# A change to a kernel

A Trainium2 kernel in raw Bass. Each change is traced through the code before it is run; then its result is given, and at the end why.

## The inputs

The reference program's inputs, by name, type and shape:

~~~text
x: float32 [16, 128, 256]
ctx_2048: float32 [16, 128, 256]
g_xattn: float32 [1]
g_ffn: float32 [1]
L0_xattn_gamma: float32 []
L0_ffn_gate_w: float32 [256, 768]
L0_ffn_up_w: float32 [256, 768]
L0_ffn_down_w: float32 [768, 256]
L0_ffn_gate_scale: float32 [768]
L0_ffn_up_scale: float32 [768]
L0_ffn_down_scale: float32 [256]
~~~

## The kernel

This version passes the check below. Parts that the changes do not touch are left out, as marked.

~~~python
import concourse.bass as bass
from concourse import mybir
from contextlib import ExitStack
NB = 16
D = 128
L = 256
NH = 8
DH = D // NH
P = 128
LT = L // P
NG = 4
PAR = 2
FILLS = LT * NG
LEAD = 15
ASIDE = 1
RING = 8
STEP = "stssttttssPTststst"
ROWS = 4
SLOTW = 32
CH = 4
NCH = NB // CH
TOK = CH * P
I = 768
IT = I // P
HT = L // P
WD = 2
EPS = 1e-5
E4M3_MIN_EXP = 2.0 ** -6
E4M3_MAGIC = 1.5 * 2.0 ** 20
HALF = HT * I // 2
HALF_BINADES = (1, 2, 4, 5, 6, 8)
HALF_ROUNDED = (2, 3, 5, 6, 7, 8)
# ... lines 33 to 36 left out
        at = {"s": FILLS * b + LEAD, "t": FILLS * b, "T": b + 1, "P": b - 1}
# ... lines 38 to 43 left out
    table, held = {}, {}
    for at, (kind, n) in enumerate(order):
        bank = at % RING
# ... lines 47 to 53 left out
        held[bank] = kind, n
    return table, held
def build(nc, x, ctx, g_xattn, g_ffn, gamma, gate_w, up_w, down_w, gate_scale, up_scale, down_scale, out):
    f32, f32r, bf16, f16, u32 = (mybir.dt.float32, mybir.dt.float32r, mybir.dt.bfloat16,
                                 mybir.dt.float16, mybir.dt.uint32)
    ALU = mybir.AluOpType
    ACT = mybir.ActivationFunctionType
    AX = mybir.AxisListType
    es = ExitStack()
    with es:
        def sb(name, shape, dt=f32):
            return es.enter_context(nc.sbuf_tensor(name, shape, dt))
        def sem(name):
            return es.enter_context(nc.semaphore(name))
        def sems(name, n):
            return [sem(f"{name}{j}") for j in range(n)]
        u_scr = nc.dram_tensor("u_scr", (NB, NH, SLOTW, L), f32, kind="Internal").ap()
        r_scr = nc.dram_tensor("r_scr", (NB, NH, L), f32, kind="Internal").ap()
        ident = sb("ident", [P, P])
        ident_b = sb("ident_b", [P, P], bf16)
        ones_b = sb("ones_b", [P, P], bf16)
        mask = sb("mask", [P, PAR])
        pick = sb("pick", [P, PAR])
        sel = sb("sel", [P, PAR, P], bf16)
        mhalf = sb("mhalf", [P, CH])
        x_sb = sb("x_sb", [P, NB, L])
        c_sb = sb("c_sb", [P, NB, L])
        km = sb("km", [P, 2, PAR, L])
        qn = sb("qn", [P, 2, L])
        qm = sb("qm", [P, 4, PAR, L])
        neg_max = sb("neg_max", [P, 2, FILLS * PAR, 2])
        nm_parts = sb("nm_parts", [P, LT, P], bf16)
        max_t = sb("max_t", [P, 2, L], bf16)
        p_t = sb("p_t", [P, 2, FILLS, PAR * L])
        v_t = sb("v_t", [P, 3, LT, NH, SLOTW])
        u_sb = sb("u_sb", [P, 2, PAR, L])
# ... lines 90 to 93 left out
        r_inv = sb("r_inv", [P, 2, CH * NH * L // P])
        stats = sb("stats", [P, NB, 6])
        mv = sb("mv", [P, NB, 2])
        veps = sb("veps", [P, NB])
        rstd = sb("rstd", [P, NB])
        stats2 = sb("stats2", [P, NB, 6])
        mv2 = sb("mv2", [P, NB, 2])
        veps2 = sb("veps2", [P, NB])
        rstd2 = sb("rstd2", [P, NB])
        neg_m2 = sb("neg_m2", [P, NB])
        shift2 = sb("shift2", [P, NB])
        xn2 = sb("xn2", [P, CH, L])
# ... lines 106 to 124 left out
        ps = es.enter_context(nc.psum_tensor("ps", [P, 8, 512], f32))
        PS_T, PS_Y = 4, 6
        PS_T0 = 0
        bank_of, last_use = bank_table()
        def gate_bank(n, m):
            return (2, 6)[m] if n == 0 else (0 if n % 2 else 2) + m
        GROUPS = ((0, 1), (1, 4), (4, 8), (8, 12), (12, 16))
        def group_of(b):
            return [n for n, (lo, hi) in enumerate(GROUPS) if lo <= b < hi][0]
# ... lines 134 to 137 left out
        w_in = sems("w_in", 3)
        consts = sem("consts")
        masks_ok = sem("masks_ok")
        sel_ok = sem("sel_ok")
        tanh_ok = sem("tanh_ok")
        coef_ok = sem("coef_ok")
        st1_ok = sem("st1_ok")
# ... lines 145 to 147 left out
        qn_ok = sem("qn_ok")
        qm_ok = sem("qm_ok")
        k_ok = sem("k_ok")
        s_ok = sems("s_ok", NG)
        max_ok = sem("max_ok")
        mx_hi = sem("mx_hi")
        mx_ok = sem("mx_ok")
        m_ok = sem("m_ok")
        mt_sb = sem("mt_sb")
        vt_sb = sem("vt_sb")
        st_ok = sems("st_ok", NG)
        exp_ok = sem("exp_ok")
# ... lines 160 to 167 left out
        rn_in = sems("rn_in", 2)
        att_ok = sem("att_ok")
        x1_ok = sem("x1_ok")
        w_and = sem("w_and")
        w_exp_ok = sem("w_exp_ok")
        w_sum = sem("w_sum")
        w_ok = sem("w_ok")
        st2_ok = sem("st2_ok")
        ag2_ok = sem("ag2_ok")
# ... lines 177 to 179 left out
        n2_ok = sem("n2_ok")
# ... lines 181 to 197 left out
        def _(sp):
            def load(src, dst, done, n):
                lo, hi = GROUPS[n]
                sp.dma_start(dst[:, lo:hi, :], src[lo:hi].rearrange("b p l -> p b l")).then_inc(done[n], 16)
            for n in range(2):
                load(x, x_sb, x_in, n)
# ... lines 204 to 218 left out
            def save_u(b):
                sp.wait_ge(u_ok, b + 1)
                for e in range(PAR):
                    dst = u_scr[b].rearrange("(g e) r q -> g e r q", e=PAR)[:, e]
                    sp.dma_start(dst, u_sb[:, b % 2, e, :]
                                 ).then_inc(u_out[b % 4], 16)
            def load_sums(c):
                for b in range(CH * c, CH * (c + 1)):
                    sp.wait_ge(u_out[b % 4], 32 * (b // 4 + 1))
                if c >= 2:
                    sp.wait_ge(inv_ok, c - 1)
                sp.dma_start(s_sp[:, c % 2, :], u_scr[CH * c:CH * (c + 1), :, 0, :].rearrange("b h q -> (b h) q")
                             ).then_inc(sum_in[c % 2], 16)
            def load_heads(c):
                if c >= 2:
                    sp.wait_ge(x1_ok, c - 1)
                for j in range(CH):
                    sp.dma_start(u_n[:, c % 2, j, :], u_scr[CH * c + j, :, 1:1 + DH, :]).then_inc(un_in[c % 2], 16)
            def save_reciprocals(c):
                sp.wait_ge(rec_ok, c + 1)
                sp.dma_start(r_scr[CH * c:CH * (c + 1)].rearrange("b h q -> (b h) q"), r_sp[:, c % 2, :]
                             ).then_inc(rec_out[c % 2], 16)
            def load_reciprocals(c):
                sp.wait_ge(rec_out[c % 2], 16 * (c // 2 + 1))
                for j in range(CH):
                    src = r_scr[CH * c + j].rearrange("h (a q) -> h a q", a=1).broadcast_to([NH, DH, L])
                    sp.dma_start(r_n[:, c % 2, j, :], src).then_inc(rn_in[c % 2], 16)
# ... lines 246 to 256 left out
            def store(c):
                if c < NCH - 2:
                    sp.wait_ge(o_ok, c + 1)
                for q in range(CH):
                    if c >= NCH - 2:
                        sp.wait_ge(last_ok, 1 if c < NCH - 1 else 2 + q // 2)
                    sp.dma_start(out[CH * c + q], o_sb[:, c % 2, L * q:L * (q + 1)]).then_inc(out_ok, 16)
# ... lines 264 to 267 left out
        def _(pool):
            nc.gpsimd.memset(ident[:], 0.0).then_inc(consts, 1)
            pool.wait_ge(consts, 1)
            nc.gpsimd.affine_select(out=ident[:], in_=ident[:], compare_op=ALU.not_equal, fill=1.0, base=0,
                                    pattern=[[-1, P]], channel_multiplier=1).then_inc(consts, 1)
            nc.gpsimd.memset(mhalf[:], -0.5).then_inc(consts, 1)
            nc.gpsimd.memset(ones_b[:], 1.0).then_inc(consts, 1)
            pool.wait_ge(consts, 4)
            nc.gpsimd.tensor_copy(ident_b[:], ident[:]).then_inc(consts, 1)
            def pow_group(n):
                lo, hi = GROUPS[n]
                pool.wait_ge(ag1_ok, hi)
                nc.gpsimd.tensor_scalar(veps[:, lo:hi], mv[:, lo:hi, 1], EPS, None, ALU.add).then_inc(v1_ok, 1)
                pool.wait_ge(v1_ok, n + 1)
                nc.gpsimd.tensor_tensor(rstd[:, lo:hi], veps[:, lo:hi], mhalf[:, 0:hi - lo], ALU.pow).then_inc(r1_ok, 1)
            def keys(b):
                pool.wait_ge(masks_ok, 1)
                pool.wait_ge(c_in[group_of(b)], 16)
                if b >= 2:
                    pool.wait_ge(max_ok, FILLS * (b - 1))
                for e in range(PAR):
                    nc.gpsimd.tensor_scalar(km[:, b % 2, e, :], c_sb[:, b, :], mask[:, e:e + 1], 1.0,
                                            ALU.mult, ALU.mult).then_inc(k_ok, 1)
            def queries(b):
                pool.wait_ge(r1_ok, group_of(b) + 1)
                if b >= 2:
                    pool.wait_ge(max_ok, FILLS * (b - 1))
                nc.gpsimd.tensor_scalar(qn[:, b % 2, :], x_sb[:, b, :], mv[:, b, 0:1], rstd[:, b:b + 1],
                                        ALU.subtract, ALU.mult).then_inc(qn_ok, 1)
                if b >= 4:
                    pool.wait_ge(exp_ok, FILLS * (b - 3))
                pool.wait_ge(qn_ok, b + 1)
                for e in range(PAR):
                    nc.gpsimd.tensor_scalar(qm[:, b % 4, e, :], qn[:, b % 2, :], mask[:, e:e + 1], 1.0,
                                            ALU.mult, ALU.mult).then_inc(qm_ok, 1)
            keys(0)
            pow_group(0)
            queries(0)
            keys(1)
            pow_group(1)
            queries(1)
            nc.gpsimd.memset(nm_parts[:], 0.0).then_inc(consts, 1)
            nc.gpsimd.memset(v_t[:].rearrange("p s t h c -> p (s t h c)"), 0.0).then_inc(consts, 1)
            pool.wait_ge(consts, 7)
            nc.gpsimd.memset(v_t[:].rearrange("p s t h c -> p (s t h) c")[:, :, 0:1], 1.0).then_inc(consts, 1)
            def rounded(k):
                m, part = k // 2, slice(HALF * (k % 2), HALF * (k % 2 + 1))
                raw, exp = w_all[:, m, part], w_exp[:, m, part]
                to = wd[:].rearrange("p t n -> p (t n)")[:, part] if m == WD else w_gu[:, m, part]
                pool.wait_ge(w_exp_ok, k + 1)
                nc.gpsimd.tensor_tensor(raw, raw, exp, ALU.add).then_inc(w_sum, 1)
                pool.wait_ge(w_sum, k + 1)
                nc.gpsimd.tensor_tensor(to, raw, exp, ALU.subtract).then_inc(w_ok, 1)
            def attention(c):
                pool.wait_ge(un_in[c % 2], 16 * CH * (c // 2 + 1))
                pool.wait_ge(rn_in[c % 2], 16 * CH * (c // 2 + 1))
                u, r = (a[:, c % 2].rearrange("p h l -> p (h l)") for a in (u_n, r_n))
                nc.gpsimd.tensor_tensor(u, u, r, ALU.mult).then_inc(att_ok, 1)
                pool.wait_ge(att_ok, c + 1)
                x1 = x_sb[:, CH * c:CH * (c + 1), :].rearrange("p h l -> p (h l)")
                nc.gpsimd.tensor_tensor(x1, u, x1, ALU.add).then_inc(x1_ok, 1)
            def rstd_chunk(c):
                pool.wait_ge(ag2_ok, CH * (c + 1))
                at = slice(CH * c, CH * (c + 1))
                nc.gpsimd.tensor_scalar(neg_m2[:, at], mv2[:, at, 0], -1.0, None, ALU.mult)
                nc.gpsimd.tensor_scalar(veps2[:, at], mv2[:, at, 1], EPS, None, ALU.add).then_inc(v2_ok, 1)
                pool.wait_ge(v2_ok, c + 1)
                nc.gpsimd.tensor_tensor(rstd2[:, at], veps2[:, at], mhalf[:], ALU.pow).then_inc(r2_ok, 1)
                pool.wait_ge(r2_ok, c + 1)
                nc.gpsimd.tensor_tensor(shift2[:, at], neg_m2[:, at], rstd2[:, at], ALU.mult).then_inc(sh2_ok, 1)
            def norm_apply_first():
                for t in range(CH):
                    q = t
                    nc.gpsimd.tensor_scalar(xn2[:, q, :], x_sb[:, t, :], mv2[:, t, 0:1], rstd2[:, t:t + 1],
                                            ALU.subtract, ALU.mult).then_inc(n2_ok, 1)
            for b in range(NB):
                if b + 2 < NB:
                    if b + 2 in (2, 4, 8, 12) and group_of(b + 2) > 1:
# ... lines 346 to 359 left out
            def result(c):
                pool.wait_ge(yo_ok, c + 1)
                x1 = x_sb[:, CH * c:CH * (c + 1), :].rearrange("p h l -> p (h l)")
                nc.gpsimd.tensor_tensor(o_sb[:, c % 2, :], yo[:, c % 2, :], x1, ALU.add).then_inc(o_ok, 1)
            for c in range(NCH):
                for it in range(IT):
                    if c == NCH - 1 and it == IT - 1:
                        break
                    n = IT * c + it
                    pool.wait_ge(fh_ok, n + 1)
                    nc.gpsimd.tensor_tensor(f_lo[:, it, :], fu[:, it % 2, :], f_hi[:, it, :].bitcast(f32),
                                            ALU.subtract).then_inc(fl_ok, 1)
                    if c == 0 and it == 4:
                        rstd_chunk(2)
# ... lines 374 to 380 left out
        def _(act):
            act.wait_ge(gates_in, 48)
            nc.scalar.activation(tanhs[:], gates[:, 0:2], ACT.Tanh).then_inc(tanh_ok, 1)
            def max_out(b):
                act.wait_ge(m_ok, b + 1)
                if b >= 2:
                    act.wait_ge(exp_ok, FILLS * (b - 1))
                nc.scalar.copy(max_t[:, b % 2, :], ps[:, bank_of["T", b][0], 0:L]).then_inc(mt_sb, 1)
            def v_out(b):
                act.wait_ge(consts, 8)
                if b >= 3:
                    act.wait_ge(pv_ok, b - 2)
                src = ps[:, bank_of["T", b][0], L:2 * L].rearrange("p (t h d) -> p t h d", t=LT, h=NH)
                nc.scalar.copy(v_t[:, b % 3, :, :, 1:1 + DH], src).then_inc(vt_sb, 1)
            def exps(b, i):
                n = FILLS * b + i
                act.wait_ge(st_ok[(n + ASIDE) % NG], n // NG + 1)
                if b >= 2 and i == 0:
                    act.wait_ge(pv_ok, b - 1)
                nc.scalar.activation(p_t[:, b % 2, i, :], ps[:, bank_of["t", n][0], :], ACT.Exp,
                                     scale=DH ** -0.5).then_inc(exp_ok, 1)
            def u_save(b):
                act.wait_ge(pv_ok, b + 1)
                if b >= 2:
                    act.wait_ge(u_out[(b - 2) % 4], 32 * ((b - 2) // 4 + 1))
                nc.scalar.copy(u_sb[:, b % 2].rearrange("p e q -> p (e q)"), ps[:, bank_of["P", b][0], :]).then_inc(u_ok, 1)
            def gate_tanh(n, it):
                act.wait_ge(gu_ok, n + 1)
                if n >= 2:
                    act.wait_ge(ga_ok, n - 1)
                nc.scalar.activation(th[:, it % 2, :], ps[:, gate_bank(n, 0), :], ACT.Tanh,
                                     scale=gs_half[:, it:it + 1]).then_inc(th_ok, 1)
            def fused_high(n, it):
                act.wait_ge(fu_ok, n + 1)
                nc.scalar.copy(f_hi[:, it, :], fu[:, it % 2, :]).then_inc(fh_ok, 1)
            def chunk_high(c):
                act.wait_ge(t_ok, c + 1)
                nc.scalar.copy(x_t[:, c, 0], ps[:, PS_T:PS_T + HT, :]).then_inc(hi_ok, 1)
            def norm_apply(c):
                act.wait_ge(sh2_ok, c + 1)
                act.wait_ge(t_ok, c)
                for q in range(CH):
                    t = CH * c + q
                    nc.scalar.activation(xn2[:, q, :], x_sb[:, t, :], ACT.Identity, bias=shift2[:, t:t + 1],
                                         scale=rstd2[:, t:t + 1]).then_inc(n2_ok, 1)
            max_out(0)
            v_out(0)
            for b in range(NB):
                for i in range(FILLS):
                    exps(b, i)
                    if i == 4 and b + 1 < NB:
                        max_out(b + 1)
                        v_out(b + 1)
                    if i == 4 and b > 0:
                        u_save(b - 1)
                    if i == 5 and b + 1 == NB:
                        act.wait_ge(coef_ok, 2)
                        gate_tanh(0, 0)
            for c in range(NCH):
# ... lines 440 to 452 left out
        def _(v):
            def stats_group(n):
                lo, hi = GROUPS[n]
                v.wait_ge(x_in[n], 16)
                for b in range(lo, hi):
                    nc.vector.bn_stats(stats[:, b, :], x_sb[:, b, :]).then_inc(st1_ok, 1)
                for b in range(lo, hi):
                    v.wait_ge(st1_ok, b + 1)
                    nc.vector.bn_aggr(mv[:, b, :], stats[:, b, :]).then_inc(ag1_ok, 1)
            def reduce_max(b, i):
                n = FILLS * b + i
                t, g = divmod(i, NG)
                v.wait_ge(s_ok[g], n // NG + 1)
                at = PAR * (NG * t + g)
                nc.vector.tensor_reduce(neg_max[:, b % 2, at:at + PAR, 0],
                                        ps[:, bank_of["s", n][0], :].rearrange("p (e l) -> p e l", e=PAR),
                                        axis=AX.X, op=ALU.max, negate=True).then_inc(max_ok, 1)
            def split_max(b):
                v.wait_ge(max_ok, FILLS * (b + 1))
                v.wait_ge(consts, 6)
                if b:
                    v.wait_ge(m_ok, b)
                parts = nm_parts[:].rearrange("p t (g r) -> p (t g) r", g=NG)
                high, low = (parts[:, :, r:ROWS:2] for r in range(2))
                pair = neg_max[:, b % 2].rearrange("p (m e) r -> p m e r", e=PAR)
                with nc.allow_low_precision(reason="the two bf16 parts add up to the float32 maximum"):
                    nc.vector.tensor_reduce(high, pair[:, :, :, 0:1], axis=AX.X, op=ALU.max).then_inc(mx_hi, 1)
                v.wait_ge(mx_hi, 2 * b + 1)
                nc.vector.tensor_reduce(pair[:, :, :, 1], parts[:, :, 0:ROWS].rearrange("p m (e r) -> p m e r", r=2)[:, :, :, 0:1],
                                        axis=AX.X, op=ALU.max, negate=True).then_inc(mx_hi, 1)
                v.wait_ge(mx_hi, 2 * b + 2)
                with nc.allow_low_precision(reason="the two bf16 parts add up to the float32 maximum"):
                    nc.vector.tensor_reduce(low, pair, axis=AX.X, op=ALU.add).then_inc(mx_ok, 1)
            def binades(k):
                m, part = k // 2, slice(HALF * (k % 2), HALF * (k % 2 + 1))
                raw, exp = w_all[:, m, part], w_exp[:, m, part]
                v.wait_ge(w_in[m], 16)
                nc.vector.tensor_scalar(exp.bitcast(u32), raw.bitcast(u32), 0x7F800000, None,
                                        ALU.bitwise_and).then_inc(w_and, 1)
                v.wait_ge(w_and, k + 1)
                nc.vector.tensor_scalar(exp, exp, E4M3_MIN_EXP, E4M3_MAGIC,
                                        ALU.max, ALU.mult).then_inc(w_exp_ok, 1)
            def reciprocals(c):
                v.wait_ge(sum_in[c % 2], 16 * (c // 2 + 1))
                nc.vector.reciprocal(r_inv[:, c % 2, :], s_sp[:, c % 2, :]).then_inc(inv_ok, 1)
                v.wait_ge(inv_ok, c + 1)
                if c >= 2:
                    v.wait_ge(rec_out[c % 2], 16 * (c // 2))
                nc.vector.tensor_scalar(r_sp[:, c % 2, :], r_inv[:, c % 2, :], c_att[:, 0:1], None,
                                        ALU.mult).then_inc(rec_ok, 1)
            def norm_chunk(c):
                v.wait_ge(x1_ok, c + 1)
                tiles = range(CH * c, CH * (c + 1))
                for t in tiles:
                    nc.vector.bn_stats(stats2[:, t, :], x_sb[:, t, :]).then_inc(st2_ok, 1)
                for t in tiles:
                    v.wait_ge(st2_ok, t + 1)
                    nc.vector.bn_aggr(mv2[:, t, :], stats2[:, t, :]).then_inc(ag2_ok, 1)
            def chunk_low(c, bank=PS_T):
                v.wait_ge(hi_ok, c + 1)
                nc.vector.tensor_tensor(x_t[:, c, 1], ps[:, bank:bank + HT, :], x_t[:, c, 0],
                                        ALU.subtract).then_inc(lo_ok, 1)
            v.wait_ge(consts, 4)
            nc.vector.tensor_reduce(mask[:], ident[:].rearrange("p (g e d) -> p e g d", g=NG, e=PAR),
                                    axis=AX.XY, op=ALU.add).then_inc(masks_ok, 1)
            pairs = ident[:].rearrange("p (g r) -> p g r", g=NG)
            for e in range(PAR):
                nc.vector.tensor_reduce(pick[:, e:e + 1], pairs[:, :, 2 * e:2 * e + 2], axis=AX.XY,
                                        op=ALU.add).then_inc(sel_ok, 1)
            v.wait_ge(sel_ok, 2)
            for e in range(PAR):
                nc.vector.tensor_scalar(sel[:, e, :], ones_b[:], pick[:, e:e + 1], None, ALU.mult).then_inc(sel_ok, 1)
            stats_group(0)
            stats_group(1)
            def between(b):
                if b == 0:
                    v.wait_ge(tanh_ok, 1)
                    nc.vector.tensor_tensor(c_att[:], tanhs[:, 0:1], gates[:, 2:3], ALU.mult).then_inc(coef_ok, 1)
                if b in (0, 3, 7):
                    stats_group({0: 2, 3: 3, 7: 4}[b])
                if b in HALF_BINADES:
                    binades(HALF_BINADES.index(b))
                if b in (7, 11, 15):
                    v.wait_ge(coef_ok, 1)
                    reciprocals((b - 7) // CH)
                if b == 9:
                    v.wait_ge(scales_in, 48)
                    nc.vector.tensor_scalar(ds_row[:], ds_row[:], tanhs[:, 1:2], None, ALU.mult)
                    nc.vector.tensor_scalar(gs_half[:], gs[:], 0.5, None, ALU.mult).then_inc(coef_ok, 1)
                    v.wait_ge(coef_ok, 2)
                    nc.vector.tensor_tensor(gus[:], gs_half[:], us[:], ALU.mult).then_inc(coef_ok, 1)
                if b == 12:
                    norm_chunk(0)
            for b in range(NB):
                for i in range(FILLS):
                    reduce_max(b, i)
                    if i == 0 and b > 1:
                        split_max(b - 1)
                    if i == 3 and b > 0:
                        between(b - 1)
                if b in (0, NB - 1):
                    split_max(b)
            between(NB - 1)
            v.wait_ge(t_ok, 1)
            nc.vector.tensor_copy(x_t[:, 0, 0], ps[:, PS_T0:PS_T0 + HT, :]).then_inc(hi_ok, 1)
            chunk_low(0, PS_T0)
            norm_chunk(1)
            v.wait_ge(coef_ok, 3)
            def scale_out(c):
                v.wait_ge(y_ok, c + 1)
                if c >= 2:
                    v.wait_ge(o_ok, c - 1)
                scale = ds_row[:].rearrange("p (a b l) -> p a b l", a=1, b=1).broadcast_to([P, 2, 2, L])
                nc.vector.tensor_tensor(yo[:, c % 2, :].rearrange("p (a b l) -> p a b l", a=2, b=2),
                                        ps[:, PS_Y:PS_Y + 2, :].rearrange("p a (b l) -> p a b l", b=2),
                                        scale, ALU.mult).then_inc(yo_ok, 1)
            for c in range(NCH):
                for it in range(IT):
                    n = IT * c + it
                    v.wait_ge(th_ok, n + 1)
                    nc.vector.scalar_tensor_tensor(ga[:, it % 2, :], th[:, it % 2, :], 1.0,
                                                   ps[:, gate_bank(n, 0), :], ALU.add, ALU.mult).then_inc(ga_ok, 1)
                    v.wait_ge(ga_ok, n + 1)
                    if n >= 2:
                        v.wait_ge(fl_ok, n - 1)
                    nc.vector.scalar_tensor_tensor(fu[:, it % 2, :], ps[:, gate_bank(n, 1), :],
                                                   gus[:, it:it + 1], ga[:, it % 2, :],
                                                   ALU.mult, ALU.mult).then_inc(fu_ok, 1)
                    if c == 0 and it == 4:
                        reciprocals(3)
                    if c > 0 and it == 1:
                        scale_out(c - 1)
                    if c == NCH - 1 and it == 3:
# ... lines 586 to 588 left out
                        nc.vector.tensor_tensor(o_sb[:, (c - 1) % 2, :], yo[:, (c - 1) % 2, :], x1,
                                                ALU.add).then_inc(last_ok, 1)
                    if it == 4 and c + 1 < NCH:
                        chunk_low(c + 1)
# ... lines 593 to 595 left out
            nc.vector.tensor_tensor(f_lo[:, IT - 1, :], fu[:, (IT - 1) % 2, :], f_hi[:, IT - 1, :].bitcast(f32),
                                    ALU.subtract).then_inc(fl_last, 1)
            v.wait_ge(o_ok, NCH - 2)
            last = (NCH - 1) % 2
            for n in range(2):
# ... lines 601 to 603 left out
                nc.vector.tensor_tensor(y.rearrange("p (b l) -> p b l", b=2),
                                        ps[:, PS_Y + n, :].rearrange("p (b l) -> p b l", b=2),
                                        ds_row[:].rearrange("p (b l) -> p b l", b=1).broadcast_to([P, 2, L]),
                                        ALU.mult).then_inc(yo_ok, 1)
                v.wait_ge(yo_ok, NCH + n)
                t = CH * (NCH - 1) + 2 * n
                nc.vector.tensor_tensor(o, y, x_sb[:, t:t + 2, :].rearrange("p h l -> p (h l)"),
                                        ALU.add).then_inc(last_ok, 1)
        @block.tensor
        def _(pe):
            def bank_free(held):
                if held is not None and held[0] == "s":
                    pe.wait_ge(max_ok, held[1] + 1)
                if held is not None and held[0] == "t":
                    pe.wait_ge(exp_ok, held[1] + 1)
                if held is not None and held[0] == "T":
                    pe.wait_ge(mt_sb, held[1] + 1)
                    pe.wait_ge(vt_sb, held[1] + 1)
                if held is not None and held[0] == "P":
                    pe.wait_ge(u_ok, held[1] + 1)
            def scores(n):
                if n >= FILLS * NB:
                    return
                b, i = divmod(n, FILLS)
                t, g = divmod(i, NG)
                if i == 0:
                    pe.wait_ge(k_ok, PAR * (b + 1))
                    pe.wait_ge(qn_ok, b + 1)
                bank, held = bank_of["s", n]
                bank_free(held)
                rows = slice(SLOTW * g, SLOTW * (g + 1))
                nc.tensor.matmul(ps[:, bank, :], qn[rows, b % 2, P * t:P * (t + 1)],
                                 km[rows, b % 2].rearrange("p e l -> p (e l)"), start=True, stop=True).then_inc(s_ok[g], 1)
            def scores_t(n):
                b, i = divmod(n, FILLS)
                t, g = i // NG, (i + ASIDE) % NG
                if i == 0:
                    pe.wait_ge(mt_sb, b + 1)
                    pe.wait_ge(qm_ok, PAR * (b + 1))
                bank, held = bank_of["t", n]
                bank_free(held)
                rows, head = slice(SLOTW * g, SLOTW * (g + 1)), slice(SLOTW * g, SLOTW * g + ROWS)
                nc.tensor.matmul(ps[:, bank, :], c_sb[rows, b, P * t:P * (t + 1)],
                                 qm[rows, b % 4].rearrange("p e l -> p (e l)"), start=True, stop=False)
                for e in range(PAR):
                    last = nc.tensor.matmul(ps[:, bank, L * e:L * (e + 1)], sel[head, e, :], max_t[head, b % 2, :],
                                            start=False, stop=(e == PAR - 1))
                last.then_inc(st_ok[g], 1)
            def turn(b):
                pe.wait_ge(mx_ok, b + 1)
                pe.wait_ge(c_in[group_of(b)], 16)
                bank, held = bank_of["T", b]
                bank_free(held)
                for t in range(LT):
                    nc.tensor.matmul(ps[:, bank, P * t:P * (t + 1)], nm_parts[:, t, :], ident_b[:],
                                     start=True, stop=True)
                for t in range(LT):
                    last = nc.tensor.transpose(ps[:, bank, L + P * t:L + P * (t + 1)], c_sb[:, b, P * t:P * (t + 1)],
                                               ident[:])
                last.then_inc(m_ok, 1)
            def weighted(b):
                pe.wait_ge(exp_ok, FILLS * (b + 1))
                pe.wait_ge(vt_sb, b + 1)
                bank, held = bank_of["P", b]
                bank_free(held)
                for e in range(PAR):
                    for t in range(LT):
                        for g in range(NG):
                            i = NG * t + (g - ASIDE) % NG
                            last = nc.tensor.matmul(ps[SLOTW * g:SLOTW * (g + 1), bank, L * e:L * (e + 1)],
                                                    v_t[:, b % 3, t, PAR * g + e, :],
                                                    p_t[:, b % 2, i, L * e:L * (e + 1)],
                                                    start=(t == 0), stop=(t == LT - 1))
                last.then_inc(pv_ok, 1)
            def transposes(c, bank=PS_T):
                pe.wait_ge(n2_ok, CH * (c + 1))
                for q in range(CH):
                    for ht in range(HT):
                        last = nc.tensor.transpose(ps[:, bank + ht, P * q:P * (q + 1)],
                                                   xn2[:, q, P * ht:P * (ht + 1)], ident[:])
                last.then_inc(t_ok, 1)
            def gate_up(c, it):
                n = IT * c + it
                if it == 0:
                    pe.wait_ge(lo_ok, c + 1)
                if n >= 2:
                    pe.wait_ge(fu_ok, n - 1)
                for m, w in enumerate((wg, wu)):
                    for j in range(2 * HT):
                        ht, part = j // 2, j % 2
                        last = nc.tensor.matmul(ps[:, gate_bank(n, m), :], w[:, ht, P * it:P * (it + 1)],
                                                x_t[:, c, part, ht, :], start=(j == 0), stop=(j == 2 * HT - 1))
                last.then_inc(gu_ok, 1)
            pe.wait_ge(consts, 5)
            for n in range(LEAD - 3):
                scores(n)
            turn(0)
            pe.wait_ge(sel_ok, 4)
            for n in range(LEAD - 3, LEAD):
                scores(n)
            for b in range(NB):
# ... lines 705 to 712 left out
                if b == NB - 1:
                    pe.wait_ge(w_ok, 6)
                    for half in range(2):
                        bank_free(last_use[gate_bank(0, half)])
# ... lines 717 to 730 left out
                if b == NB - 2:
                    pe.wait_ge(max_ok, FILLS * NB)
                    for bank in range(PS_T0, PS_T0 + HT):
                        bank_free(last_use[bank])
# ... lines 735 to 771 left out
_INS = ["x", "ctx_2048", "g_xattn", "g_ffn", "L0_xattn_gamma", "L0_ffn_gate_w", "L0_ffn_up_w", "L0_ffn_down_w",
        "L0_ffn_gate_scale", "L0_ffn_up_scale", "L0_ffn_down_scale"]
def kernel(**inputs):
# ... lines 775 to 780 left out
    for name in _INS:
# ... lines 782 to 785 left out
        args.append(nc.dram_tensor(f"in_{name}", a.shape, mybir.dt.from_np(a.dtype), kind="ExternalInput").ap())
    shape = (NB, D, L)
    result = nc.dram_tensor("out_x", shape, mybir.dt.float32, kind="ExternalOutput").ap()
# ... lines 789 to 792 left out
~~~

## The check

Each version is built for the chip and then run in the instruction-level simulator with its race detector on. The run must end, and the outputs must be finite and agree with the reference within bounds. A version can fail by a data race, a semaphore race, a deadlock, NaN or inf, wrong values, a read of memory that it has not written, or a refusal by the build. The simulator fills memory that was never written with NaN and refuses most reads of bytes that still belong to an earlier tile. The race detector takes semaphore waits and drains, with what follows from them, as order. Queue order serves between TensorE's matmuls and transposes, except in the row-tile case below; on another engine it does not order a compute instruction's write after an earlier compute instruction's read, whatever the distance. It also counts as data races, when nothing orders them, two engines on one PSUM bank and 32-partition quadrant, reads included; two matmuls from different row tiles of one tiling mode into one bank and quadrant; and two Pool instructions in which different Q7 cores both read or both write the same 16 partitions, the cores being counted from each operand's start partition. A wait on an engine's compute instruction covers its earlier compute instructions. Most reads of SBUF or PSUM bytes last written under another tensor's name are refused, padding included.

## Change 1, to the kernel above

~~~diff
--- before.py
+++ after.py
@@ -15,7 +15,6 @@
 ASIDE = 1
 RING = 8
 STEP = "stssttttssPTststst"
-ROWS = 4
 SLOTW = 32
 CH = 4
 NCH = NB // CH
@@ -70,20 +69,15 @@
         u_scr = nc.dram_tensor("u_scr", (NB, NH, SLOTW, L), f32, kind="Internal").ap()
         r_scr = nc.dram_tensor("r_scr", (NB, NH, L), f32, kind="Internal").ap()
         ident = sb("ident", [P, P])
-        ident_b = sb("ident_b", [P, P], bf16)
-        ones_b = sb("ones_b", [P, P], bf16)
         mask = sb("mask", [P, PAR])
-        pick = sb("pick", [P, PAR])
-        sel = sb("sel", [P, PAR, P], bf16)
+        one = sb("one", [P, PAR])
         mhalf = sb("mhalf", [P, CH])
         x_sb = sb("x_sb", [P, NB, L])
         c_sb = sb("c_sb", [P, NB, L])
-        km = sb("km", [P, 2, PAR, L])
-        qn = sb("qn", [P, 2, L])
-        qm = sb("qm", [P, 4, PAR, L])
-        neg_max = sb("neg_max", [P, 2, FILLS * PAR, 2])
-        nm_parts = sb("nm_parts", [P, LT, P], bf16)
-        max_t = sb("max_t", [P, 2, L], bf16)
+        km = sb("km", [P, 4, PAR, L])
+        qn = sb("qn", [P, 3, L])
+        qm = sb("qm", [P, 2, PAR, L])
+        nm = sb("nm", [P, 2, LT, P])
         p_t = sb("p_t", [P, 2, FILLS, PAR * L])
         v_t = sb("v_t", [P, 3, LT, NH, SLOTW])
         u_sb = sb("u_sb", [P, 2, PAR, L])
@@ -94,6 +88,7 @@
         r_inv = sb("r_inv", [P, 2, CH * NH * L // P])
         stats = sb("stats", [P, NB, 6])
         mv = sb("mv", [P, NB, 2])
+        neg_m = sb("neg_m", [P, NB])
         veps = sb("veps", [P, NB])
         rstd = sb("rstd", [P, NB])
         stats2 = sb("stats2", [P, NB, 6])
@@ -138,7 +133,7 @@
         w_in = sems("w_in", 3)
         consts = sem("consts")
         masks_ok = sem("masks_ok")
-        sel_ok = sem("sel_ok")
+        nm_ok = sem("nm_ok")
         tanh_ok = sem("tanh_ok")
         coef_ok = sem("coef_ok")
         st1_ok = sem("st1_ok")
@@ -150,10 +145,7 @@
         k_ok = sem("k_ok")
         s_ok = sems("s_ok", NG)
         max_ok = sem("max_ok")
-        mx_hi = sem("mx_hi")
-        mx_ok = sem("mx_ok")
         m_ok = sem("m_ok")
-        mt_sb = sem("mt_sb")
         vt_sb = sem("vt_sb")
         st_ok = sems("st_ok", NG)
         exp_ok = sem("exp_ok")
@@ -168,8 +160,8 @@
         rn_in = sems("rn_in", 2)
         att_ok = sem("att_ok")
         x1_ok = sem("x1_ok")
-        w_and = sem("w_and")
         w_exp_ok = sem("w_exp_ok")
+        w_mag = sem("w_mag")
         w_sum = sem("w_sum")
         w_ok = sem("w_ok")
         st2_ok = sem("st2_ok")
@@ -271,50 +263,44 @@
             nc.gpsimd.affine_select(out=ident[:], in_=ident[:], compare_op=ALU.not_equal, fill=1.0, base=0,
                                     pattern=[[-1, P]], channel_multiplier=1).then_inc(consts, 1)
             nc.gpsimd.memset(mhalf[:], -0.5).then_inc(consts, 1)
-            nc.gpsimd.memset(ones_b[:], 1.0).then_inc(consts, 1)
-            pool.wait_ge(consts, 4)
-            nc.gpsimd.tensor_copy(ident_b[:], ident[:]).then_inc(consts, 1)
+            pool.wait_ge(consts, 3)
             def pow_group(n):
                 lo, hi = GROUPS[n]
                 pool.wait_ge(ag1_ok, hi)
+                nc.gpsimd.tensor_scalar(neg_m[:, lo:hi], mv[:, lo:hi, 0], -1.0, None, ALU.mult)
                 nc.gpsimd.tensor_scalar(veps[:, lo:hi], mv[:, lo:hi, 1], EPS, None, ALU.add).then_inc(v1_ok, 1)
                 pool.wait_ge(v1_ok, n + 1)
                 nc.gpsimd.tensor_tensor(rstd[:, lo:hi], veps[:, lo:hi], mhalf[:, 0:hi - lo], ALU.pow).then_inc(r1_ok, 1)
             def keys(b):
-                pool.wait_ge(masks_ok, 1)
+                pool.wait_ge(masks_ok, 3)
                 pool.wait_ge(c_in[group_of(b)], 16)
-                if b >= 2:
-                    pool.wait_ge(max_ok, FILLS * (b - 1))
-                for e in range(PAR):
-                    nc.gpsimd.tensor_scalar(km[:, b % 2, e, :], c_sb[:, b, :], mask[:, e:e + 1], 1.0,
-                                            ALU.mult, ALU.mult).then_inc(k_ok, 1)
+                if b >= 4:
+                    pool.wait_ge(exp_ok, FILLS * (b - 3))
+                for s in range(PAR):
+                    nc.gpsimd.tensor_scalar(km[:, b % 4, s, :], c_sb[:, b, :], mask[:, 1 - s:2 - s], one[:, s:s + 1],
+                                            ALU.mult, ALU.add).then_inc(k_ok, 1)
             def queries(b):
                 pool.wait_ge(r1_ok, group_of(b) + 1)
-                if b >= 2:
-                    pool.wait_ge(max_ok, FILLS * (b - 1))
-                nc.gpsimd.tensor_scalar(qn[:, b % 2, :], x_sb[:, b, :], mv[:, b, 0:1], rstd[:, b:b + 1],
-                                        ALU.subtract, ALU.mult).then_inc(qn_ok, 1)
-                if b >= 4:
-                    pool.wait_ge(exp_ok, FILLS * (b - 3))
-                pool.wait_ge(qn_ok, b + 1)
-                for e in range(PAR):
-                    nc.gpsimd.tensor_scalar(qm[:, b % 4, e, :], qn[:, b % 2, :], mask[:, e:e + 1], 1.0,
-                                            ALU.mult, ALU.mult).then_inc(qm_ok, 1)
+                if b >= 3:
+                    pool.wait_ge(qm_ok, PAR * (b - 2))
+                nc.gpsimd.tensor_scalar(qn[:, b % 3, :], x_sb[:, b, :], neg_m[:, b:b + 1], rstd[:, b:b + 1],
+                                        ALU.add, ALU.mult).then_inc(qn_ok, 1)
             keys(0)
             pow_group(0)
             queries(0)
             keys(1)
             pow_group(1)
             queries(1)
-            nc.gpsimd.memset(nm_parts[:], 0.0).then_inc(consts, 1)
             nc.gpsimd.memset(v_t[:].rearrange("p s t h c -> p (s t h c)"), 0.0).then_inc(consts, 1)
-            pool.wait_ge(consts, 7)
+            pool.wait_ge(consts, 4)
             nc.gpsimd.memset(v_t[:].rearrange("p s t h c -> p (s t h) c")[:, :, 0:1], 1.0).then_inc(consts, 1)
             def rounded(k):
                 m, part = k // 2, slice(HALF * (k % 2), HALF * (k % 2 + 1))
                 raw, exp = w_all[:, m, part], w_exp[:, m, part]
                 to = wd[:].rearrange("p t n -> p (t n)")[:, part] if m == WD else w_gu[:, m, part]
                 pool.wait_ge(w_exp_ok, k + 1)
+                nc.gpsimd.tensor_scalar(exp, exp, E4M3_MIN_EXP, E4M3_MAGIC, ALU.max, ALU.mult).then_inc(w_mag, 1)
+                pool.wait_ge(w_mag, k + 1)
                 nc.gpsimd.tensor_tensor(raw, raw, exp, ALU.add).then_inc(w_sum, 1)
                 pool.wait_ge(w_sum, k + 1)
                 nc.gpsimd.tensor_tensor(to, raw, exp, ALU.subtract).then_inc(w_ok, 1)
@@ -338,8 +324,8 @@
             def norm_apply_first():
                 for t in range(CH):
                     q = t
-                    nc.gpsimd.tensor_scalar(xn2[:, q, :], x_sb[:, t, :], mv2[:, t, 0:1], rstd2[:, t:t + 1],
-                                            ALU.subtract, ALU.mult).then_inc(n2_ok, 1)
+                    nc.gpsimd.tensor_scalar(xn2[:, q, :], x_sb[:, t, :], neg_m2[:, t:t + 1], rstd2[:, t:t + 1],
+                                            ALU.add, ALU.mult).then_inc(n2_ok, 1)
             for b in range(NB):
                 if b + 2 < NB:
                     if b + 2 in (2, 4, 8, 12) and group_of(b + 2) > 1:
@@ -381,13 +367,9 @@
         def _(act):
             act.wait_ge(gates_in, 48)
             nc.scalar.activation(tanhs[:], gates[:, 0:2], ACT.Tanh).then_inc(tanh_ok, 1)
-            def max_out(b):
+            def v_out(b):
+                act.wait_ge(consts, 5)
                 act.wait_ge(m_ok, b + 1)
-                if b >= 2:
-                    act.wait_ge(exp_ok, FILLS * (b - 1))
-                nc.scalar.copy(max_t[:, b % 2, :], ps[:, bank_of["T", b][0], 0:L]).then_inc(mt_sb, 1)
-            def v_out(b):
-                act.wait_ge(consts, 8)
                 if b >= 3:
                     act.wait_ge(pv_ok, b - 2)
                 src = ps[:, bank_of["T", b][0], L:2 * L].rearrange("p (t h d) -> p t h d", t=LT, h=NH)
@@ -423,13 +405,11 @@
                     t = CH * c + q
                     nc.scalar.activation(xn2[:, q, :], x_sb[:, t, :], ACT.Identity, bias=shift2[:, t:t + 1],
                                          scale=rstd2[:, t:t + 1]).then_inc(n2_ok, 1)
-            max_out(0)
             v_out(0)
             for b in range(NB):
                 for i in range(FILLS):
                     exps(b, i)
                     if i == 4 and b + 1 < NB:
-                        max_out(b + 1)
                         v_out(b + 1)
                     if i == 4 and b > 0:
                         u_save(b - 1)
@@ -463,35 +443,27 @@
                 n = FILLS * b + i
                 t, g = divmod(i, NG)
                 v.wait_ge(s_ok[g], n // NG + 1)
-                at = PAR * (NG * t + g)
-                nc.vector.tensor_reduce(neg_max[:, b % 2, at:at + PAR, 0],
+                if b >= 2:
+                    v.wait_ge(m_ok, b - 1)
+                to = nm[:, b % 2, t, :].rearrange("p (g s r) -> p g s r", g=NG, s=PAR)
+                nc.vector.tensor_reduce(to[:, g, :, 0],
                                         ps[:, bank_of["s", n][0], :].rearrange("p (e l) -> p e l", e=PAR),
                                         axis=AX.X, op=ALU.max, negate=True).then_inc(max_ok, 1)
-            def split_max(b):
-                v.wait_ge(max_ok, FILLS * (b + 1))
-                v.wait_ge(consts, 6)
-                if b:
-                    v.wait_ge(m_ok, b)
-                parts = nm_parts[:].rearrange("p t (g r) -> p (t g) r", g=NG)
-                high, low = (parts[:, :, r:ROWS:2] for r in range(2))
-                pair = neg_max[:, b % 2].rearrange("p (m e) r -> p m e r", e=PAR)
-                with nc.allow_low_precision(reason="the two bf16 parts add up to the float32 maximum"):
-                    nc.vector.tensor_reduce(high, pair[:, :, :, 0:1], axis=AX.X, op=ALU.max).then_inc(mx_hi, 1)
-                v.wait_ge(mx_hi, 2 * b + 1)
-                nc.vector.tensor_reduce(pair[:, :, :, 1], parts[:, :, 0:ROWS].rearrange("p m (e r) -> p m e r", r=2)[:, :, :, 0:1],
-                                        axis=AX.X, op=ALU.max, negate=True).then_inc(mx_hi, 1)
-                v.wait_ge(mx_hi, 2 * b + 2)
-                with nc.allow_low_precision(reason="the two bf16 parts add up to the float32 maximum"):
-                    nc.vector.tensor_reduce(low, pair, axis=AX.X, op=ALU.add).then_inc(mx_ok, 1)
+            def shifted_queries(b):
+                v.wait_ge(m_ok, b + 1)
+                v.wait_ge(qn_ok, b + 1)
+                if b >= 2:
+                    v.wait_ge(exp_ok, FILLS * (b - 1))
+                for e in range(PAR):
+                    nc.vector.scalar_tensor_tensor(qm[:, b % 2, e, :], ps[:, bank_of["T", b][0], 0:L],
+                                                   mask[:, 1 - e:2 - e], qn[:, b % 3, :],
+                                                   ALU.mult, ALU.add).then_inc(qm_ok, 1)
             def binades(k):
                 m, part = k // 2, slice(HALF * (k % 2), HALF * (k % 2 + 1))
                 raw, exp = w_all[:, m, part], w_exp[:, m, part]
                 v.wait_ge(w_in[m], 16)
                 nc.vector.tensor_scalar(exp.bitcast(u32), raw.bitcast(u32), 0x7F800000, None,
-                                        ALU.bitwise_and).then_inc(w_and, 1)
-                v.wait_ge(w_and, k + 1)
-                nc.vector.tensor_scalar(exp, exp, E4M3_MIN_EXP, E4M3_MAGIC,
-                                        ALU.max, ALU.mult).then_inc(w_exp_ok, 1)
+                                        ALU.bitwise_and).then_inc(w_exp_ok, 1)
             def reciprocals(c):
                 v.wait_ge(sum_in[c % 2], 16 * (c // 2 + 1))
                 nc.vector.reciprocal(r_inv[:, c % 2, :], s_sp[:, c % 2, :]).then_inc(inv_ok, 1)
@@ -512,16 +484,14 @@
                 v.wait_ge(hi_ok, c + 1)
                 nc.vector.tensor_tensor(x_t[:, c, 1], ps[:, bank:bank + HT, :], x_t[:, c, 0],
                                         ALU.subtract).then_inc(lo_ok, 1)
-            v.wait_ge(consts, 4)
+            nc.vector.memset(nm[:].rearrange("p s t c -> p (s t c)"), 0.0).then_inc(nm_ok, 1)
+            v.wait_ge(consts, 2)
             nc.vector.tensor_reduce(mask[:], ident[:].rearrange("p (g e d) -> p e g d", g=NG, e=PAR),
                                     axis=AX.XY, op=ALU.add).then_inc(masks_ok, 1)
-            pairs = ident[:].rearrange("p (g r) -> p g r", g=NG)
-            for e in range(PAR):
-                nc.vector.tensor_reduce(pick[:, e:e + 1], pairs[:, :, 2 * e:2 * e + 2], axis=AX.XY,
-                                        op=ALU.add).then_inc(sel_ok, 1)
-            v.wait_ge(sel_ok, 2)
-            for e in range(PAR):
-                nc.vector.tensor_scalar(sel[:, e, :], ones_b[:], pick[:, e:e + 1], None, ALU.mult).then_inc(sel_ok, 1)
+            firsts = ident[:].rearrange("p (g s r) -> p g s r", g=NG, s=PAR)
+            for s in range(PAR):
+                nc.vector.tensor_reduce(one[:, s:s + 1], firsts[:, :, s, 0:1], axis=AX.XY,
+                                        op=ALU.add).then_inc(masks_ok, 1)
             stats_group(0)
             stats_group(1)
             def between(b):
@@ -543,15 +513,14 @@
                     nc.vector.tensor_tensor(gus[:], gs_half[:], us[:], ALU.mult).then_inc(coef_ok, 1)
                 if b == 12:
                     norm_chunk(0)
+            v.wait_ge(nm_ok, 1)
             for b in range(NB):
                 for i in range(FILLS):
                     reduce_max(b, i)
-                    if i == 0 and b > 1:
-                        split_max(b - 1)
                     if i == 3 and b > 0:
                         between(b - 1)
-                if b in (0, NB - 1):
-                    split_max(b)
+                        shifted_queries(b - 1)
+            shifted_queries(NB - 1)
             between(NB - 1)
             v.wait_ge(t_ok, 1)
             nc.vector.tensor_copy(x_t[:, 0, 0], ps[:, PS_T0:PS_T0 + HT, :]).then_inc(hi_ok, 1)
@@ -617,7 +586,7 @@
                 if held is not None and held[0] == "t":
                     pe.wait_ge(exp_ok, held[1] + 1)
                 if held is not None and held[0] == "T":
-                    pe.wait_ge(mt_sb, held[1] + 1)
+                    pe.wait_ge(qm_ok, PAR * (held[1] + 1))
                     pe.wait_ge(vt_sb, held[1] + 1)
                 if held is not None and held[0] == "P":
                     pe.wait_ge(u_ok, held[1] + 1)
@@ -632,31 +601,27 @@
                 bank, held = bank_of["s", n]
                 bank_free(held)
                 rows = slice(SLOTW * g, SLOTW * (g + 1))
-                nc.tensor.matmul(ps[:, bank, :], qn[rows, b % 2, P * t:P * (t + 1)],
-                                 km[rows, b % 2].rearrange("p e l -> p (e l)"), start=True, stop=True).then_inc(s_ok[g], 1)
+                nc.tensor.matmul(ps[:, bank, :], qn[rows, b % 3, P * t:P * (t + 1)],
+                                 km[rows, b % 4].rearrange("p e l -> p (e l)"), start=True, stop=True).then_inc(s_ok[g], 1)
             def scores_t(n):
                 b, i = divmod(n, FILLS)
                 t, g = i // NG, (i + ASIDE) % NG
                 if i == 0:
-                    pe.wait_ge(mt_sb, b + 1)
                     pe.wait_ge(qm_ok, PAR * (b + 1))
                 bank, held = bank_of["t", n]
                 bank_free(held)
-                rows, head = slice(SLOTW * g, SLOTW * (g + 1)), slice(SLOTW * g, SLOTW * g + ROWS)
-                nc.tensor.matmul(ps[:, bank, :], c_sb[rows, b, P * t:P * (t + 1)],
-                                 qm[rows, b % 4].rearrange("p e l -> p (e l)"), start=True, stop=False)
+                rows = slice(SLOTW * g, SLOTW * (g + 1))
                 for e in range(PAR):
-                    last = nc.tensor.matmul(ps[:, bank, L * e:L * (e + 1)], sel[head, e, :], max_t[head, b % 2, :],
-                                            start=False, stop=(e == PAR - 1))
+                    last = nc.tensor.matmul(ps[:, bank, L * e:L * (e + 1)], km[rows, b % 4, 1 - e, P * t:P * (t + 1)],
+                                            qm[rows, b % 2, e, :], start=True, stop=True)
                 last.then_inc(st_ok[g], 1)
             def turn(b):
-                pe.wait_ge(mx_ok, b + 1)
+                pe.wait_ge(max_ok, FILLS * (b + 1))
                 pe.wait_ge(c_in[group_of(b)], 16)
                 bank, held = bank_of["T", b]
                 bank_free(held)
                 for t in range(LT):
-                    nc.tensor.matmul(ps[:, bank, P * t:P * (t + 1)], nm_parts[:, t, :], ident_b[:],
-                                     start=True, stop=True)
+                    nc.tensor.transpose(ps[:, bank, P * t:P * (t + 1)], nm[:, b % 2, t, :], ident[:])
                 for t in range(LT):
                     last = nc.tensor.transpose(ps[:, bank, L + P * t:L + P * (t + 1)], c_sb[:, b, P * t:P * (t + 1)],
                                                ident[:])
@@ -694,11 +659,10 @@
                         last = nc.tensor.matmul(ps[:, gate_bank(n, m), :], w[:, ht, P * it:P * (it + 1)],
                                                 x_t[:, c, part, ht, :], start=(j == 0), stop=(j == 2 * HT - 1))
                 last.then_inc(gu_ok, 1)
-            pe.wait_ge(consts, 5)
+            pe.wait_ge(consts, 2)
             for n in range(LEAD - 3):
                 scores(n)
             turn(0)
-            pe.wait_ge(sel_ok, 4)
             for n in range(LEAD - 3, LEAD):
                 scores(n)
             for b in range(NB):
~~~

### Trace

1. Hunks in diff order:
   - Constants and buffers: `ROWS`, `ident_b`, `ones_b`, `pick`, `sel`, `neg_max`, `nm_parts` and `max_t` go. `one`, `nm` and `neg_m` come. Rings become `km` 4, `qn` 3, `qm` 2.
   - Semaphores: `sel_ok`, `mx_hi`, `mx_ok`, `mt_sb` and `w_and` go. `nm_ok` and `w_mag` come.
   - Pool: `consts` renumbered to 5 in all; `keys`, `queries`, `rounded`, `norm_apply_first` and `pow_group` altered.
   - ACT: `max_out` removed, and `v_out` takes its `m_ok` wait.
   - DVE: `reduce_max` writes `nm`; `split_max` is replaced by `shifted_queries`, which reads the T bank; `binades` is shortened; `one` is built.
   - PE: T banks are freed on `qm_ok` and `vt_sb`; `scores`, `scores_t` and `turn` use the new operands; the first waits change.

2. Algebra of the new form. `mask[e]` selects rows 16e..16e+15 of each 32-row slot, and `one[s]` is 1 at row 32g+16s. `km[s] = c*mask[1-s] + one[s]`, so s=0 holds head 1's keys in rows 16–31, a 1 at row 0 and zeros in rows 1–15. A score is then q1·c1 + qn[row 0]. The negated maximum lands in `to[:, g, 0, 0]` and is transposed to row 32g. `qm[1] = T*mask[0] + qn` gives -(max+q0)+q0 = -max there. `scores_t` for e=1 uses `km` 1-e=0, giving q1·c1-max. e=0 mirrors this at row 16. The values are right up to fp32 rounding.

3. Constants. Memset, affine_select and the `mhalf` memset give `consts` 1, 2, 3. PE and DVE wait for 2 and need only `ident`. Can `mhalf`'s increment meet that wait early? A wait on an engine's compute instruction covers its earlier compute instructions, and these are on one Pool queue, so affine_select is covered. The later memsets give 4 and 5, and `v_out` waits for 5.

4. First writes. `nm` is zeroed whole, then `v.wait_ge(nm_ok, 1)` precedes the reductions. `one` and `mask` give `masks_ok` 3, which `keys` awaits. `neg_m` is issued before `veps`, whose `v1_ok` wait covers it; `neg_m2` is likewise covered by `v2_ok`. Every `qm` byte used is written by the two `scalar_tensor_tensor` instructions. The T bank's columns 0..255 are written on all partitions by the two transposes.

5. `km` reuse. `keys(4)` waits for `exp_ok` 8, so block 0's exponentials, its `scores_t` and its earlier `scores` are done. `keys(9)` waits for 48, through block 5. `keys(15)` waits for 96, through block 11. This closes the reuse.

6. `qn` reuse. `queries(3)` waits for `qm_ok` 2, so both of block 0's shifted writes are done. Those followed `m_ok` 1, after `turn(0)` waited for `max_ok` 8, so PE's score reads are finished too. `queries(9)` waits for 14 and `queries(15)` for 26, by the same chain. `qm` reuse: `shifted_queries(2)` waits for `exp_ok` 8, and b=15 waits for 112, through block 13. Both hold.

7. `nm` reuse. `reduce_max(2, i)` waits for `m_ok` 1, and b=15 for 14; each proves the transpose from the same half is complete.

8. Progress. `scores_t(8b)` needs `shifted_queries(b)` at DVE (b+1, i=3), which needs scores up to 8b+11. Before block b, PE has issued scores through 8b+14, and `turn(b)` too, so no cycle appears. At DVE (13,3), `between(12)` waits for `x1_ok` before `shifted_queries(12)`, while `queries(15)` wants `qm_ok` 26. Could Pool be stuck there before `attention(0)`? The Pool calls are left out, but formerly `queries(15)` waited for `max_ok` 112, unreachable from DVE (13,3), so in the passing version `attention(0)` had to precede it. That order is unchanged.

9. `rounded(k)` has its multiply on Pool in place; `w_mag` k+1 orders it before the add. `binades` is now one raw-bit operation. `rounded(5)` in Pool block 8 needs DVE (9,3), whose keys come from Pool block 7. No cycle.

10. Operand legality. `scalar_tensor_tensor` takes one PSUM tensor, one SBUF tensor and an SBUF pointer scalar, all starting at partition 0. The Trainium skill's "PSUM — Partial Sum Buffer" page allows a VectorE instruction one PSUM tensor input. `scores_t` now uses `start=True` on disjoint column halves with nothing accumulating afterwards, so clearing bits is harmless.

11. Who reads the T bank? Formerly `max_out` and `v_out` both ran on ACT. Now DVE reads `ps[:, bank_of["T", b][0], 0:L]` in `shifted_queries(b)`, while ACT reads `ps[:, bank_of["T", b][0], L:2 * L]` in `v_out(b)`. Same bank, all four quadrants, disjoint columns. Does anything separate them? DVE waits for `m_ok` b+1, `qn_ok` b+1 and `exp_ok` 8(b-1). ACT waits for `consts` 5, `m_ok` b+1 and `pv_ok` b-2. Neither waits for the other's `vt_sb` or `qm_ok`.

12. Indirect order at b=0. DVE reaches (1,3) after scores 0..11, all issued before `turn(0)`, and then passes on `m_ok` 1 and `qn_ok` 1. No PE wait for `vt_sb` precedes these. ACT passes on `m_ok` 1 and `consts` 5; `consts` carries only Pool memsets after `queries(1)`, and none of them depends on `qm_ok`. No path runs either way.

13. Middle trip b=8. `v_out(8)` sits after exps(7,4), which implies only `shifted_queries(7)`. `shifted_queries(8)` needs `m_ok` 9 and `exp_ok` 56, through block 6. PE frees the bank and waits for `vt_sb` 9 only later. The last trip b=15 has the same shape: `v_out(15)` follows exps(14,4), and DVE waits for `exp_ok` 112. The pair is unordered on every block. The PSUM page says ScalarE-read with VectorE-read collides even on disjoint columns of one bank and quadrant.

14. Weighing. Arithmetic, ring reuse and progress hold on the printed lines. The bank freeing in `bank_free` waits for both readers but does not order them with each other. The forecast is a data race between ACT and DVE on the T bank, first met at block 0, since both reads start from the same `m_ok` value. No earlier refusal or hang is indicated.

Verdict before the run: it fails with a data race (chance of passing: 4 in 100).

### Result

The version failed with a data race.

~~~text
PsumBankConflict: PSUM bank conflict (core 0): DVE READ(ps) and the earlier Activation READ(ps) both use PSUM bank 4, partitions 0-31, and nothing orders them: the earlier instruction is Activation instruction #2 and engine DVE is only synchronized with Activation instructions through #1.
Prior Instruction I-516 : ACT TensorCopy wait:S[m_ok]>=1 out=[dt.float32@v_t_set+1:[[1536, 128], [32, 16], [1, 16]]] in=[dt.float32@ps_set+2304:[[4096, 128], [1, 256]]]  update:S[vt_sb]++1
Current Instruction I-1097 : DVE TensorScalarPtr wait:S[qn_ok]>=1 out=[dt.float32@qm_set:[[1024, 128], [1, 256]]] in=[dt.float32@ps_set+2048:[[4096, 128], [1, 256]], dt.float32@mask_set+1:[[2, 128], [1, 1]], dt.float32@qn_set:[[768, 128], [1, 256]]] op0=AluOpType.mult reverse0=False op1=AluOpType.add reverse1=False apply_transpose=False is_tensor_scalar_addr=False is_scalar_tensor_tensor=True is_tensor_tensor_scan=False negate_second_output=False  update:S[qm_ok]++1
~~~

## Trying a fix

Steps 11 to 13 found this: ACT I-516 is `v_out(0)`, reading bank 4 columns 256..511; DVE I-1097 is `shifted_queries(0)`, reading columns 0..255. DVE knows ACT only through #1, not #2. A DVE wait on `vt_sb` `b + 1` supplies the order, since `v_out(b)` never needs `qm_ok` of its own block.

~~~diff
--- before.py
+++ after.py
@@ -452,4 +452,5 @@
             def shifted_queries(b):
                 v.wait_ge(m_ok, b + 1)
+                v.wait_ge(vt_sb, b + 1)
                 v.wait_ge(qn_ok, b + 1)
                 if b >= 2:
~~~

Every T bank is read by ACT first and DVE second, and `bank_free` still waits for both. The new risk is a cycle: `v_out(b)` follows `exps(b - 1, 4)`, which needs the fifth `t` of block b-1. In `STEP` that precedes `T`, hence `turn(b)`, and uses `qm_ok` of block b-1, already given. For b=0, `consts` 5 needs only the earlier statistics. No cycle appears; values and left-out lines remain the smaller risk. Chance of passing: 88 in 100.

The patched version passed the check.

The pass confirms that ordering the T-bank reads removes the conflict; the patched version was not run on a chip. The patch cures the fault, giving up only DVE reading before ACT. "`consts` 5 needs only the earlier statistics" is too narrow: `keys` also waits for `masks_ok` 3 and `c_in` 16, both met without `vt_sb`. The forecast's issue order rests on left-out lines.

## Why change 1 failed

The check and the Trainium skill's PSUM page give the rule: two engines on one bank and quadrant conflict when nothing orders their accesses, reads included. Before the change, `max_out` and `v_out` both read the T bank from the Activation engine, whose queue that page calls strict FIFO. A chip would be harmed when the reads overlap: the page measured `PSUM_COLLISION` and wrong read data even at disjoint columns.

The trace in hindsight. The forecast was right. Step 11 decided it by listing each reader's waits, and step 12 followed block 0, the block in the message. The result confirms that no order exists at block 0; the unordered pairs claimed for b=8 and b=15 in step 13 were not reported by the run, though the printed waits support them. The Pool call positions in steps 8 and 9 rest partly on left-out lines. The patched version keeps the arithmetic, the ring reuse and the Pool waits of steps 2 to 9, and it passed this check.

To carry over. When one of several reads of a PSUM bank moves to another engine, look for an order between the readers, by a direct wait or by a chain through other engines, if they share a 32-partition quadrant; a writer that waits for both does not separate them, and disjoint columns do not help.
